# A change to a kernel

A Trainium2 kernel in raw Bass. Each change is traced through the code before it is run; then its result is given, and at the end why.

## The inputs

The reference program's inputs, by name, type and shape:

~~~text
x: float32 [12500, 64]
src: int32 [200000]
dst: int32 [200000]
edge_attr_64: float32 [200000, 64]
edge_weight1: float32 [200000, 1]
L0_gnn_We1: float32 [64, 64]
L0_gnn_be1: float32 [64]
L0_gnn_We2: float32 [64, 64]
L0_gnn_be2: float32 [64]
L0_gnn_Wn1: float32 [128, 128]
L0_gnn_bn1: float32 [128]
L0_gnn_Wn2: float32 [128, 64]
L0_gnn_bn2: float32 [64]
L0_gnn_Ws1: float32 [64, 64]
L0_gnn_bs1: float32 [64]
L0_gnn_Ws2: float32 [64, 64]
L0_gnn_bs2: float32 [64]
~~~

## The kernel

This version passes the check below.

~~~python
from contextlib import ExitStack
import numpy as np
import concourse.bass as bass
from concourse import mybir
from concourse.alu_op_type import AluOpType as ALU
F32 = mybir.dt.float32
BF16 = mybir.dt.bfloat16
I32 = mybir.dt.int32
U8 = mybir.dt.uint8
ACT = mybir.ActivationFunctionType
AX_X = mybir.AxisListType.X
LN2 = float(np.log(2.0))
P = 128
PAIR = 2 * P
QUAD = 2 * PAIR
W = 64
RING = 4
ARING = 16
EPS = 1e-5
def reached(i, n):
    return not isinstance(i, int) or i >= n
def steps(eng, first, last, peel, unroll, body, tail=0):
    start = first + peel
    assert start % unroll == 0
    stop = start + max(0, (last - tail - start) // unroll * unroll)
    for i in range(first, min(start, last)):
        body(i, i % unroll)
    if stop > start:
        with eng.Fori(start, stop - unroll + 1, unroll) as base:
            for u in range(unroll):
                body(base + u, u)
    for i in range(stop, last):
        body(i, i % unroll)
def per_ring(i, u, ring, count):
    if isinstance(i, int):
        return count * (i // ring + 1)
    return (i - u + ring) * (count // ring)
def gnn_layer(nc, x, src, dst, edge_attr, dist, We1, be1, We2, be2, Wn1, bn1, Wn2, bn2,
              Ws1, bs1, Ws2, bs2, out):
    N, D = x.shape
    E = src.shape[0]
    F = 2 * D
    assert D == 64 and F == P and N > P
    PB = 125
    NB = N // PB
    assert PB * NB == N and NB % 4 == 0
    NG = NB // 4
    NS = 5
    GS = NG // NS
    assert NS * GS == NG
    SB = -(-N // P)
    SB += SB % 2
    NQ = -(-E // QUAD)
    FULL = E // QUAD
    REM = E - FULL * QUAD
    REMP = REM - PAIR
    assert FULL == NQ - 1 and REMP > 0 and PAIR % REMP == 0 and REMP % 64 == 0
    NT = 4 * NQ
    RG = -(-NQ // P)
    RL = NQ - (RG - 1) * P
    assert RG > 1 and RL > 1
    def rows_of(g):
        return P if g < RG - 1 else RL
    with ExitStack() as ctx:
        ctx.enter_context(nc.allow_non_contiguous_dma(reason="small tables"))
        def sb(name, shape, dt=F32):
            return ctx.enter_context(nc.sbuf_tensor(name, shape, dt))
        def sem(name):
            return ctx.enter_context(nc.semaphore(name))
        rel_tab = nc.dram_tensor("rel_tab", (RG * P, QUAD), U8, kind="Internal").ap()
        w_tab = nc.dram_tensor("w_tab", (1, RG * P * 2), I32, kind="Internal").ap()
        ident = sb("ident", [P, P])
        iota_i = sb("iota_i", [P, P], I32)
        iota_pi = sb("iota_pi", [P, 1], I32)
        iota_n = sb("iota_n", [P, P])
        iota_p = sb("iota_p", [P, 1])
        iota_w = sb("iota_w", [P, W], U8)
        ones_b = sb("ones_b", [P, P], BF16)
        shift = sb("shift", [P, 3, P])
        cutb = sb("cutb", [P, 1])
        we1 = sb("we1", [P, D])
        we2 = sb("we2", [P, P])
        wn1 = sb("wn1", [P, 2, F])
        wn2 = sb("wn2", [P, D])
        ws1 = sb("ws1", [P, D])
        ws2 = sb("ws2", [P, D])
        we2s = sb("we2s", [D, D])
        ws2m = sb("ws2m", [P, 1])
        be1c = sb("be1c", [P, 1])
        bn1c = sb("bn1c", [P, 1])
        bs1c = sb("bs1c", [P, 1])
        neg_b = sb("neg_b", [P, 3])
        bs2r = sb("bs2r", [P, D])
        bmean = sb("bmean", [P, 1])
        brow = sb("brow", [P, 2, D])
        bsum = sb("bsum", [P, 2, 4, D])
        brow1 = sb("brow1", [P, QUAD], BF16)
        brow2 = sb("brow2", [P, QUAD], BF16)
        biasb = sb("biasb", [P, QUAD], BF16)
        rows_i = sb("rows_i", [P, 2, RG, QUAD], I32)
        rows_d = sb("rows_d", [P, RG, QUAD])
        rel_u8 = sb("rel_u8", [P, RG, QUAD], U8)
        dmin = sb("dmin", [P, RG, 2])
        dmax = sb("dmax", [P, RG, 2])
        w_i = sb("w_i", [P, RG, 2], I32)
        w_all = sb("w_all", [1, NQ * 2], I32)
        srcT = sb("srcT", [P, NT], I32)
        relT = sb("relT", [P, NT])
        cutT = sb("cutT", [P, NT])
        spanmax = sb("spanmax", [P, 1])
        flagf = sb("flagf", [1, 2])
        flag_i = sb("flag_i", [1, 2], I32)
        acc = sb("acc", [P, SB * P])
        xs = sb("xs", [P, NB, D])
        xmean = sb("xmean", [P, NB])
        ea = sb("ea", [P, RING, 2, P])
        ga = sb("ga", [P, ARING, 2, 2, D])
        xw = sb("xw", [P, RING, D])
        xwT = sb("xwT", [D, 2, P])
        bw = sb("bw", [P, RING, F])
        relb = sb("relb", [P, RING, PAIR], U8)
        ohT = sb("ohT", [P, 2, PAIR])
        oh = sb("oh", [P, RING, 4, W])
        xe = sb("xe", [P, 2, 2, PAIR])
        lg = sb("lg", [P, 2, QUAD + PAIR])
        hid = sb("hid", [P, 2, QUAD + PAIR])
        gcut = sb("gcut", [P, PAIR])
        msg = sb("msg", [P, 2, 4, D])
        rows_f = [rows_i[:, 0].bitcast(F32), rows_i[:, 1].bitcast(F32), rows_d]
        w_bc = rows_i[:, 0].rearrange("p g e -> p (g e)")[:, 0:NQ * 2]
        dstT = rows_i[:, 1].rearrange("p g e -> p (g e)")[:, 0:NT].bitcast(F32)
        dst_i = rows_d[:, :, :].rearrange("p g e -> p (g e)")[:, 0:NT].bitcast(I32)
        gen_flat = sb("gen_flat", [P, 10 * P])
        gen_oh = gen_flat[:, 0:8 * P].rearrange("p (k t w) -> p k t w", k=2, w=P)
        gen_idx = gen_flat[:, 8 * P:8 * P + 8].bitcast(I32)
        gen_rel = gen_flat[:, 9 * P:9 * P + 8].rearrange("p (k t) -> p k t", k=2)
        sq = sb("sq", [P, 2, 4, D])
        svar, rstd, rsq, rcor = (sb(n, [P, NB]) for n in ("svar", "rstd", "rsq", "rcor"))
        ps = ctx.enter_context(nc.psum_tensor("ps", [P, 8, 512], F32))
        ps_xe, ps_w, ps_hg, ps_s = (ps[:, b, :] for b in (4, 5, 6, 7))
        ps_b = ps_s[:, P:2 * P]
        ld_src = [sem(f"ld_src{k}") for k in range(2)]
        ld_dst, ld_dist, ld_x, ld_wn, ld_w, ld_bd, ld_b = (sem(n) for n in (
            "ld_dst", "ld_dist", "ld_x", "ld_wn", "ld_w", "ld_bd", "ld_b"))
        zeroed, rows_zeroed, consts, iotas, iota_f, dve_chain = (sem(n) for n in (
            "zeroed", "rows_zeroed", "consts", "iotas", "iota_f", "dve_chain"))
        src_rows, rel_rows, row_t, row_e = (sem(n) for n in ("src_rows", "rel_rows", "row_t", "row_e"))
        rel_ready, rel_stored, rel_begun, w_ready, w_stored, w_loaded = (sem(n) for n in (
            "rel_ready", "rel_stored", "rel_begun", "w_ready", "w_stored", "w_loaded"))
        span_ready, span_t, flag_ready = sem("span_ready"), sem("span_t"), sem("flag_ready")
        acc_zeroed, shifted, bias_mm, bias_ready = (sem(n) for n in ("acc_zeroed", "shifted", "bias_mm", "bias_ready"))
        w_t, w_e, b_mm, b_e = (sem(n) for n in ("w_t", "w_e", "b_mm", "b_e"))
        s_ea = [sem(f"s_ea{k}") for k in range(RING)]
        s_ga = [sem(f"s_ga{k}") for k in range(ARING)]
        s_xw = [sem(f"s_xw{k}") for k in range(RING)]
        s_rel = [sem(f"s_rel{k}") for k in range(RING)]
        xe_t, xe_e, oht_b, oh_b, z_mm, n_abs, e_abs, n_exp, e_exp, z_ln, hid_b, hg_mm, gc_b, msg_b, sc_mm, flushed = (
            sem(n) for n in ("xe_t", "xe_e", "oht_b", "oh_b", "z_mm", "n_abs", "e_abs", "n_exp", "e_exp", "z_ln", "hid_b",
                             "hg_mm", "gc_b", "msg_b", "sc_mm", "flushed"))
        g_wbc, g_dst, g_idx, g_begun, g_a, g_rel, g_src = (sem(n) for n in (
            "g_wbc", "g_dst", "g_idx", "g_begun", "g_a", "g_rel", "g_src"))
        g_oh, g_mm, g_add = ([sem(f"{n}{k}") for k in range(2)] for n in ("g_oh", "g_mm", "g_add"))
        x_sum, x_two, xc_ready = sem("x_sum"), sem("x_two"), sem("xc_ready")
        h_mm, h_abs, h_exp, h_ln, h_b, y_mm, y_add, y_sq, y_sum, y_out, s_out = (sem(n) for n in (
            "h_mm", "h_abs", "h_exp", "h_ln", "h_b", "y_mm", "y_add", "y_sq", "y_sum", "y_out", "s_out"))
        block = ctx.enter_context(nc.Block())
        def row(v):
            return v.rearrange("(a f) -> a f", a=1)
        def col(v):
            return v.rearrange("(f a) -> f a", a=1)
        def general_of(eng):
            eng.wait_ge(flag_ready, 1)
            return eng.value_load(flag_i[0:1, 0:1], min_val=0, max_val=1)
        N_DST = 4
        XCOLS = 3 * RG
        @block.sync
        def _(sp):
            def load_tail(t, to, done):
                sp.dma_start(to[0:RL - 1, RG - 1, :],
                             t[(RG - 1) * P * QUAD:FULL * QUAD].rearrange("(r e) -> r e", e=QUAD)).then_inc(done, 16)
                sp.dma_start(to[RL - 1:RL, RG - 1, 0:PAIR],
                             t[FULL * QUAD:FULL * QUAD + PAIR].rearrange("(r e) -> r e", r=1)).then_inc(done, 16)
                sp.dma_start(to[RL - 1:RL, RG - 1, PAIR:QUAD].rearrange("r (k e) -> r k e", e=REMP),
                             t[FULL * QUAD + PAIR:E].rearrange("(r e) -> r e", r=1).unsqueeze(1).broadcast_to(
                                 [1, PAIR // REMP, REMP])).then_inc(done, 16)
            def head(t, g0, g1):
                return t[g0 * P * QUAD:g1 * P * QUAD].rearrange("(g p e) -> p g e", p=P, e=QUAD)
            ed = dist.rearrange("e a -> (e a)")
            sp.dma_start(rows_i[:, 0, 0:1, :], head(src, 0, 1)).then_inc(ld_src[0], 16)
            sp.dma_start(rows_i[:, 1, 0:RG - 1, :], head(dst, 0, RG - 1)).then_inc(ld_dst, 16)
            sp.wait_ge(rows_zeroed, 1)
            load_tail(dst, rows_i[:, 1], ld_dst)
            def load_ea(q, u):
                if reached(q, RING):
                    sp.wait_ge(xe_t, q - (RING - 1))
                if isinstance(q, int) and q == NQ - 1:
                    full = edge_attr[q * QUAD:q * QUAD + PAIR, :].rearrange("(p j) d -> p (j d)", j=2)
                    sp.dma_start(ea[:, u, 0, :], full).then_inc(s_ea[u], 16)
                    part = edge_attr[q * QUAD + PAIR:E, :].rearrange("(p j) d -> p (j d)", j=2)
                    sp.dma_start(ea[0:REMP // 2, u, 1, :], part).then_inc(s_ea[u], 16)
                else:
                    quad = edge_attr[bass.ds(q * QUAD, QUAD), :]
                    sp.dma_start(ea[:, u, :, :], quad.rearrange("(k p j) d -> p k (j d)", p=P, j=2)).then_inc(s_ea[u], 16)
            def load_rel(q, u):
                if reached(q, RING):
                    sp.wait_ge(oht_b, q - (RING - 1))
                    sp.sem_inc(rel_begun, 1)
                for k in range(2):
                    pair = rel_tab[bass.ds(q, 1), k * PAIR:(k + 1) * PAIR]
                    sp.dma_start(relb[k * W:(k + 1) * W, u, :], pair.broadcast_to([W, PAIR])).then_inc(s_rel[u], 16)
            def load_xw(q, u, firsts):
                if reached(q, RING):
                    sp.wait_ge(w_t, q - (RING - 1))
                for k in range(2):
                    sp.dma_start(xw[k * W:(k + 1) * W, u, :], x[bass.ds(firsts[k], W), :]).then_inc(s_xw[u], 16)
            for q in range(RING):
                load_ea(q, q)
            sp.dma_start(rows_f[2][:, 0:RG - 1, :], head(ed, 0, RG - 1)).then_inc(ld_dist, 16)
            load_tail(ed, rows_f[2], ld_dist)
            sp.dma_start(rows_i[:, 0, 1:RG - 1, :], head(src, 1, RG - 1)).then_inc(ld_src[1], 16)
            load_tail(src, rows_i[:, 0], ld_src[1])
            def load_x():
                xv = x.rearrange("(p b) d -> p b d", b=NB)
                for n in range(NS):
                    blocks = slice(4 * GS * n, 4 * GS * (n + 1))
                    sp.dma_start(xs[0:PB, blocks, :], xv[:, blocks, :]).then_inc(ld_x, 16)
            sp.wait_ge(w_loaded, 16)
            sp.wait_ge(rel_stored, 16)
            def fast_step(q, u):
                if isinstance(q, int):
                    firsts = [sp.value_load(w_all[0:1, q * 2 + k:q * 2 + k + 1], min_val=0, max_val=N - W)
                              for k in range(2)]
                else:
                    _, firsts = nc.values_load_multi_w_load_instructions(
                        w_all[0:1, bass.ds(q * 2, 2)], engines=(mybir.EngineType.SP,), min_val=0, max_val=N - W)
                load_rel(q, u)
                load_xw(q, u, firsts)
                if reached(q, RING):
                    load_ea(q, u)
            def general_step(q, u):
                if reached(q, 1):
                    sp.wait_ge(g_a, q * 128)
                sp.wait_ge(g_dst, 3)
                sp.dma_start(gen_idx[:, 0:4], srcT[:, bass.ds(q * 4, 4)]).then_inc(g_idx, 16)
                sp.dma_start(gen_idx[:, 4:8], dst_i[:, bass.ds(q * 4, 4)]).then_inc(g_idx, 16)
                if reached(q, RING):
                    load_ea(q, u)
            general = general_of(sp)
            with sp.If(general):
                sp.wait_ge(g_src, 1)
                sp.dma_start(w_bc, w_tab[:, 0:NQ * 2].broadcast_to([P, NQ * 2])).then_inc(g_wbc, 16)
                load_x()
                steps(sp, 0, NQ, RING, RING, general_step, tail=1)
            with sp.Else():
                for q in range(RING):
                    fast_step(q, q)
                load_x()
                steps(sp, RING, NQ, 0, RING, fast_step, tail=1)
            ov = out.rearrange("(p b) d -> p b d", b=NB)
            for n in range(NS):
                blocks = slice(4 * GS * n, 4 * GS * (n + 1))
                sp.wait_ge(y_out, n + 1)
                sp.dma_start(ov[:, blocks, :], xs[0:PB, blocks, :]).then_inc(s_out, 16)
            sp.wait_ge(s_out, 16 * NS)
        @block.gpsimd
        def _(pool):
            pool.memset(ident[:, :], 0.0).then_inc(consts, 1)
            pool.wait_ge(consts, 1)
            pool.affine_select(out=ident[:, :], in_=ident[:, :], compare_op=ALU.not_equal, fill=1.0,
                               base=0, pattern=[[-1, P]], channel_multiplier=1).then_inc(consts, 1)
            pool.iota(iota_i[:, :], pattern=[[1, P]], base=0, channel_multiplier=0).then_inc(iotas, 1)
            pool.iota(iota_pi[:, :], pattern=[[1, 1]], base=0, channel_multiplier=1).then_inc(iotas, 1)
            def gather_rows(to, idx, done):
                for t in range(4):
                    pool.indirect_dma_start(to[:, t % 2, t // 2, :], None, x,
                                            bass.IndirectOffsetOnAxis(ap=idx[:, t:t + 1], axis=0)).then_inc(done, 16)
            def fast_step(q):
                if q % P == 0:
                    pool.wait_ge(row_e, 1 if q == 0 else 2 * RG + q // P + 1)
                if q >= ARING:
                    pool.wait_ge(xe_t, q - (ARING - 1))
                gather_rows(ga[:, q % ARING], srcT[:, 4 * q:4 * q + 4], s_ga[q % ARING])
            def general_step(q, u):
                pool.wait_ge(g_idx, q * 32 + 32)
                if reached(q, 1):
                    pool.wait_ge(xe_t, q)
                pool.sem_inc(g_begun, 1)
                gather_rows(ga[:, 0], gen_idx[:, 0:4], g_a)
                gather_rows(ga[:, 1], gen_idx[:, 4:8], g_a)
            for q in range(ARING):
                fast_step(q)
            general = general_of(pool)
            with pool.If(general):
                for q in range(ARING):
                    pool.wait_ge(s_ga[q], 64)
                pool.wait_ge(g_src, 1)
                steps(pool, 0, NQ, RING, RING, general_step, tail=1)
            with pool.Else():
                for q in range(ARING, NQ):
                    fast_step(q)
        @block.tensor
        def _(pe):
            pe.wait_ge(consts, 2)
            def transpose_rows(k, g, n):
                rows = rows_of(g)
                if n >= 2:
                    pe.wait_ge(row_e, n - 1)
                for t in range(4):
                    first = (t // 2) * PAIR + t % 2
                    mm = pe.transpose(ps[:, 6 + n % 2, t * P:t * P + rows],
                                      rows_f[k][0:rows, g, first:first + PAIR - 1:2], ident[0:rows, 0:rows])
                mm.then_inc(row_t, 1)
            pe.wait_ge(src_rows, 1)
            transpose_rows(0, 0, 0)
            pe.wait_ge(span_ready, 1)
            pe.transpose(ps[0:1, 5, 0:P], spanmax[:, 0:1], ident[:, :]).then_inc(span_t, 1)
            pe.wait_ge(rel_rows, 1)
            for g in range(RG):
                transpose_rows(1, g, 1 + g)
            pe.wait_ge(ld_dist, 64)
            for g in range(RG):
                transpose_rows(2, g, RG + 1 + g)
            pe.wait_ge(src_rows, 2)
            for g in range(1, RG):
                transpose_rows(0, g, 2 * RG + g)
            pe.wait_ge(ld_w, 16 * 10)
            pe.wait_ge(row_e, XCOLS)
            pe.wait_ge(shifted, 1)
            pe.matmul(ps[:, 7, 0:D], shift[:, 0, :], wn2[:, :], start=True, stop=True)
            pe.matmul(ps[:, 7, D:2 * D], shift[0:D, 1, :], we2s[:, :], start=True, stop=True)
            pe.matmul(ps[:, 7, 2 * D:3 * D], shift[0:D, 2, :], ws2[0:D, :], start=True, stop=True).then_inc(bias_mm, 1)
            pe.wait_ge(bias_ready, 1)
            pe.wait_ge(ld_bd, 16 * 4)
            pe.wait_ge(ld_wn, 64)
            def window_landed(q, u):
                pe.wait_ge(s_xw[u], per_ring(q, u, RING, 32))
                if reached(q, 1):
                    pe.wait_ge(w_e, q)
            def window_turned(u):
                pe.transpose(ps_w[0:D, 0:P], xw[:, u, :], ident[:, :]).then_inc(w_t, 1)
            def transposes(q, v):
                u = v % RING
                pe.wait_ge(s_ea[u], per_ring(q, u, RING, 16) + (16 if isinstance(q, int) and q == NQ - 1 else 0))
                pe.wait_ge(s_ga[v], per_ring(q, v, ARING, 64))
                if reached(q, 1):
                    pe.wait_ge(xe_e, q)
                for k in range(2):
                    pe.transpose(ps_xe[:, k * P:(k + 1) * P], ea[:, u, k, :], ident[:, :])
                for j in range(2):
                    mm = pe.transpose(ps_xe[:, PAIR + j * P:PAIR + (j + 1) * P],
                                      ga[:, v, j, :, :].rearrange("p k d -> p (k d)"), ident[:, :])
                mm.then_inc(xe_t, 1)
            def window_share(q, u):
                pe.wait_ge(w_e, q + 1)
                if reached(q, 1):
                    pe.wait_ge(b_e, q)
                if reached(q, 5):
                    pe.wait_ge(flushed, q - 4)
                pe.matmul(ps_b, xwT[:, u % 2, :], wn1[0:D, 1, :], start=True, stop=True).then_inc(b_mm, 1)
            def gates_in(u, slot):
                for j in range(2):
                    half = slice(j * D, (j + 1) * D)
                    for k in range(2):
                        mm = pe.matmul(ps[k * D:(k + 1) * D, 2 * (u % 2) + j, PAIR:PAIR + P], we1[half, :],
                                       xe[half, slot, 0, k * P:(k + 1) * P], start=True, stop=True)
                return mm
            def front(q, u):
                pe.wait_ge(xe_e, q + 1)
                if reached(q, 2):
                    pe.wait_ge(hid_b, q - 1)
                pe.wait_ge(oht_b, q + 1)
                pe.wait_ge(b_e, q + 1)
                for end in range(2):
                    for k in range(2):
                        half = slice(k * D, (k + 1) * D)
                        weights, rows = (wn1[half, 0, :], xe[half, u % 2, 1, :]) if end == 0 else (bw[half, u, :], ohT[half, u % 2, :])
                        pe.matmul(ps[:, 2 * (u % 2) + k, 0:PAIR], weights, rows,
                                  start=(end == 0), stop=(end == 1), skip_group_check=True)
                gates_in(u, u % 2).then_inc(z_mm, 1)
            def mid(q, u):
                pe.wait_ge(hid_b, q + 1)
                if reached(q, 1):
                    pe.wait_ge(msg_b, q)
                pe.matmul(ps_hg[:, :], ones_b[:, :], biasb[:, :], start=True, stop=False, skip_group_check=True)
                for t in range(4):
                    pe.matmul(ps_hg[:, t * D:(t + 1) * D], hid[:, u % 2, t * P:(t + 1) * P], wn2[:, :],
                              start=False, stop=False, skip_group_check=True)
                gates = ps_hg[:, PAIR:2 * PAIR].rearrange("p (k j d) -> p k j d", k=2, j=2)
                for j in range(2):
                    mm = pe.matmul(gates[:, :, j, :], hid[:, u % 2, QUAD + j * P:QUAD + (j + 1) * P],
                                   we2[:, :].rearrange("p (k d) -> p k d", k=2),
                                   start=False, stop=(j == 1), skip_group_check=True)
                mm.then_inc(hg_mm, 1)
            def back(q, u):
                pe.wait_ge(oh_b, q + 1)
                pe.wait_ge(msg_b, q + 1)
                if reached(q, 1):
                    pe.wait_ge(flushed, q)
                for j in range(2):
                    for k in range(2):
                        mm = pe.matmul(ps_s[k * D:(k + 1) * D, 0:W], msg[:, u % 2, 2 * k + j, :],
                                       oh[:, u, 2 * k + j, :], start=(j == 0), stop=(j == 1))
                mm.then_inc(sc_mm, 1)
            def fast_step(s, v):
                known = isinstance(s, int)
                u = v % RING
                if known and s == 0:
                    for q in range(3):
                        window_landed(q, q)
                        window_turned(q)
                        if q < 2:
                            window_share(q, q)
                    transposes(0, 0)
                if not known or s < NQ:
                    front(s, u)
                if not known or s + 3 < NQ:
                    window_landed(s + 3, (u + 3) % RING)
                if not known or s + 1 < NQ:
                    transposes(s + 1, (v + 1) % ARING)
                if not known or s + 3 < NQ:
                    window_turned((u + 3) % RING)
                if not known or s + 2 < NQ:
                    window_share(s + 2, (u + 2) % RING)
                if not known or s >= 2:
                    back(s - 2, (u - 2) % RING)
                if not known or 1 <= s <= NQ:
                    mid(s - 1, (u - 1) % RING)
            def general_step(q, u):
                pe.wait_ge(s_ea[u], per_ring(q, u, RING, 16) + (16 if isinstance(q, int) and q == NQ - 1 else 0))
                pe.wait_ge(g_a, q * 128 + 128)
                if reached(q, 1):
                    pe.wait_ge(xe_e, q)
                for k in range(2):
                    pe.transpose(ps_xe[:, k * P:(k + 1) * P], ea[:, u, k, :], ident[:, :])
                for end in range(2):
                    for j in range(2):
                        mm = pe.transpose(ps[:, 4 + end, PAIR + j * P:PAIR + (j + 1) * P],
                                          ga[:, end, j, :, :].rearrange("p k d -> p (k d)"), ident[:, :])
                mm.then_inc(xe_t, 1)
                pe.wait_ge(xe_e, q + 1)
                if reached(q, 2):
                    pe.wait_ge(hid_b, q - 1)
                for end in range(2):
                    for k in range(2):
                        half = slice(k * D, (k + 1) * D)
                        pe.matmul(ps[:, 2 * (u % 2) + k, 0:PAIR], wn1[half, end, :], xe[half, end, 1, :],
                                  start=(end == 0), stop=(end == 1), skip_group_check=True)
                gates_in(u, 0).then_inc(z_mm, 1)
                mid(q, u)
                with pe.Fori(0, SB // 2) as b:
                    for k in range(2):
                        pe.wait_ge(msg_b, q + 1)
                        pe.wait_ge(g_oh[k], q * (SB // 2) + b + 1)
                        pe.wait_ge(g_add[1 - k], q * (SB // 2) + b + 1)
                        for t in range(4):
                            mm = pe.matmul(ps_s[0:D, 0:P], msg[:, u % 2, t, :], gen_oh[:, k, t, :],
                                           start=(t == 0), stop=(t == 3))
                        mm.then_inc(g_mm[k], 1)
            general = general_of(pe)
            with pe.If(general):
                steps(pe, 0, NQ, RING, RING, general_step, tail=1)
            with pe.Else():
                steps(pe, 0, NQ + 2, ARING, ARING, fast_step, tail=4)
            accv = acc[:, 0:N].rearrange("f (p b) -> f b p", b=NB)
            def node_hidden(k, u):
                if reached(k, 2):
                    pe.wait_ge(h_b, k - 1)
                for h in range(2):
                    mm = pe.matmul(ps[h * D:(h + 1) * D, u, 0:2 * PB].rearrange("f (b p) -> f b p", b=2),
                                   ws1[:, :], accv[:, bass.ds(k * 4 + 2 * h, 2), :],
                                   start=True, stop=True)
                mm.then_inc(h_mm, 1)
            def node_out(k, u):
                pe.wait_ge(h_b, k + 1)
                if reached(k, 2):
                    pe.wait_ge(y_add, k - 1)
                for c in range(2):
                    for h in range(2):
                        half = slice(h * D, (h + 1) * D)
                        mm = pe.matmul(ps[0:PB, 4 + 2 * u + h, c * D:(c + 1) * D],
                                       hid[half, u, c * PB:(c + 1) * PB], ws2[half, :], start=True, stop=True)
                mm.then_inc(y_mm, 1)
            pe.wait_ge(flushed, NQ)
            node_hidden(0, 0)
            for k in range(1, NG + 1):
                if k < NG:
                    node_hidden(k, k % 2)
                node_out(k - 1, (k - 1) % 2)
        @block.scalar
        def _(act):
            act.preload_act_table_set("sigmoid_and_others")
            def evacuate_rows(to, g, n):
                act.wait_ge(row_t, n + 1)
                rows = rows_of(g)
                tv = to[:, 4 * P * g:4 * (P * g + rows)].rearrange("p (r t) -> p t r", t=4)
                pv = ps[:, 6 + n % 2, :].rearrange("p (t r) -> p t r", t=4)[:, :, 0:rows]
                return tv, pv
            tv, pv = evacuate_rows(srcT, 0, 0)
            act.copy(tv, pv).then_inc(row_e, 1)
            for r in range(2):
                for h in range(2):
                    act.dma_start(wn1[r * D:(r + 1) * D, h, :], Wn1[h * D:(h + 1) * D, :]).then_inc(ld_wn, 16)
            act.wait_ge(zeroed, 1)
            for h in range(2):
                half = slice(h * D, (h + 1) * D)
                act.dma_start(we1[half, :], We1).then_inc(ld_bd, 16)
                act.dma_start(we2[half, half], We2).then_inc(ld_bd, 16)
            act.dma_start(wn2[:, :], Wn2).then_inc(ld_w, 16)
            act.dma_start(we2s[:, :], We2).then_inc(ld_w, 16)
            act.dma_start(bn1c[:, :], col(bn1)).then_inc(ld_w, 16)
            for h in range(2):
                half = slice(h * D, (h + 1) * D)
                act.dma_start(be1c[half, :], col(be1)).then_inc(ld_w, 16)
                act.dma_start(bs1c[half, :], col(bs1)).then_inc(ld_w, 16)
                act.dma_start(ws1[half, :], Ws1).then_inc(ld_w, 16)
                if h == 0:
                    act.dma_start(ws2[half, :], Ws2).then_inc(ld_w, 16)
            act.dma_start(ws2[D:P, :], Ws2).then_inc(ld_b, 16)
            for h, v in enumerate((bn2, be2)):
                act.dma_start(brow[:, h, :], row(v).broadcast_to([P, D])).then_inc(ld_b, 16)
            act.dma_start(bs2r[:, :], row(bs2).broadcast_to([P, D])).then_inc(ld_b, 16)
            act.wait_ge(iotas, 2)
            act.copy(iota_n[:, :], iota_i[:, :]).then_inc(iota_f, 1)
            act.copy(iota_w[:, :], iota_i[:, 0:W]).then_inc(iota_f, 1)
            for h in range(2):
                ins = act.activation(iota_p[h * W:(h + 1) * W, :], iota_pi[h * W:(h + 1) * W, :], ACT.Copy, bias=float(-W * h))
            ins.then_inc(iota_f, 1)
            act.wait_ge(w_ready, 1)
            act.dma_start(w_tab.rearrange("a (g p c) -> p (a g) c", p=P, c=2), w_i[:, :, :]).then_inc(w_stored, 16)
            act.wait_ge(rel_ready, 1)
            act.dma_start(rel_tab.rearrange("(g p) e -> p g e", p=P), rel_u8[:, :, :]).then_inc(rel_stored, 16)
            for g in range(RG):
                tv, pv = evacuate_rows(relT, g, 1 + g)
                act.copy(tv, pv).then_inc(row_e, 1)
            act.wait_ge(w_stored, 16)
            act.dma_start(w_all[:, :], w_tab[:, 0:NQ * 2]).then_inc(w_loaded, 16)
            for r in range(RG):
                tv, pv = evacuate_rows(cutT, r, RG + 1 + r)
                act.activation(tv, pv, ACT.Sigmoid, bias=cutb[:, 0:1], scale=-5.0).then_inc(row_e, 1)
            act.preload_act_table_set("natural_log_exp_and_others")
            for r in range(1, RG):
                tv, pv = evacuate_rows(srcT, r, 2 * RG + r)
                act.copy(tv, pv).then_inc(row_e, 1)
            act.wait_ge(ld_w, 16 * 10)
            def evacuate(q, u):
                act.wait_ge(xe_t, q + 1)
                if reached(q, 2):
                    act.wait_ge(z_mm, q - 1)
                act.copy(xe[:, u % 2, :, :].rearrange("p h e -> p (h e)"), ps_xe[:, :]).then_inc(xe_e, 1)
            def sizes(q, u):
                act.wait_ge(z_mm, q + 1)
                if reached(q, 2):
                    act.wait_ge(hid_b, q - 1)
                z = ps[:, 2 * (u % 2):2 * (u % 2) + 2, :]
                act.activation(lg[:, u % 2, 0:QUAD].rearrange("p (k e) -> p k e", k=2), z[:, :, 0:PAIR],
                               ACT.Abs, bias=bn1c[:, 0:1]).then_inc(n_abs, 1)
                act.activation(lg[:, u % 2, QUAD:QUAD + PAIR].rearrange("p (j e) -> p j e", j=2), z[:, :, PAIR:PAIR + P],
                               ACT.Abs, bias=be1c[:, 0:1]).then_inc(e_abs, 1)
            def logs(q, u):
                ln_n, ln_e = lg[:, u % 2, 0:QUAD], lg[:, u % 2, QUAD:QUAD + PAIR]
                act.wait_ge(n_abs, q + 1)
                act.activation(ln_n, ln_n, ACT.Exp, scale=-1.0).then_inc(n_exp, 1)
                act.wait_ge(e_abs, q + 1)
                act.activation(ln_e, ln_e, ACT.Exp, scale=-1.0).then_inc(e_exp, 1)
                act.wait_ge(n_exp, q + 1)
                act.activation(ln_n, ln_n, ACT.Ln, bias=1.0)
                act.wait_ge(e_exp, q + 1)
                act.activation(ln_e, ln_e, ACT.Ln, bias=1.0).then_inc(z_ln, 1)
            def fast_step(q, u):
                if isinstance(q, int) and q == 0:
                    evacuate(0, 0)
                sizes(q, u)
                if not isinstance(q, int) or q + 1 < NQ:
                    evacuate(q + 1, (u + 1) % RING)
                logs(q, u)
            def general_step(q, u):
                act.wait_ge(xe_t, q + 1)
                act.copy(xe[:, 0, :, :].rearrange("p h e -> p (h e)"), ps_xe[:, :])
                act.copy(xe[:, 1, 1, :], ps_w[:, PAIR:2 * PAIR]).then_inc(xe_e, 1)
                sizes(q, u)
                logs(q, u)
            general = general_of(act)
            with act.If(general):
                steps(act, 0, NQ, RING, RING, general_step, tail=1)
            with act.Else():
                steps(act, 0, NQ, RING, RING, fast_step, tail=1)
            def node_log(k, u):
                act.wait_ge(h_mm, k + 1)
                if reached(k, 2):
                    act.wait_ge(h_b, k - 1)
                part = lg[:, u, 0:2 * PB]
                act.activation(part, ps[:, u, 0:2 * PB], ACT.Abs, bias=bs1c[:, 0:1]).then_inc(h_abs, 1)
                act.wait_ge(h_abs, k + 1)
                act.activation(part, part, ACT.Exp, scale=-1.0).then_inc(h_exp, 1)
                act.wait_ge(h_exp, k + 1)
                act.activation(part, part, ACT.Ln, bias=1.0).then_inc(h_ln, 1)
            def node_square(k, u):
                act.wait_ge(y_add, k + 1)
                if reached(k, 2):
                    act.wait_ge(y_sum, k - 1)
                act.activation(sq[0:PB, u, :, :], xs[0:PB, bass.ds(k * 4, 4), :], ACT.Square).then_inc(y_sq, 1)
            def node_step(k, u):
                known = isinstance(k, int)
                if not known or k < NG:
                    node_log(k, u)
                if not known or k >= 1:
                    node_square(k - 1, 1 - u)
            steps(act, 0, NG + 1, 4, 2, node_step, tail=1)
        @block.vector
        def _(dve):
            chain = [0]
            def link(ins):
                chain[0] += 1
                ins.then_inc(dve_chain, 1)
                dve.wait_ge(dve_chain, chain[0])
            dve.memset(rows_i[:, 1, RG - 1, :], 0).then_inc(rows_zeroed, 1)
            dve.memset(cutb[:, :], 17.5)
            dve.memset(we1[:, :], 0.0)
            dve.memset(we2[:, :], 0.0)
            dve.memset(biasb[:, :], 0.0)
            dve.memset(ones_b[:, :], 1.0)
            dve.memset(shift[:, :, :], -LN2).then_inc(zeroed, 1)
            dve.wait_ge(ld_src[0], 16)
            dve.tensor_copy(rows_f[0][:, 0, :], rows_i[:, 0, 0, :]).then_inc(src_rows, 1)
            dve.wait_ge(ld_dst, 16 * N_DST)
            link(dve.tensor_copy(rows_f[1][:, :, :], rows_i[:, 1, :, :]))
            drows = rows_f[1][:, :, :].rearrange("p g (k e) -> p g k e", k=2)
            dve.tensor_reduce(dmax[:, :, :], drows, AX_X, ALU.max)
            link(dve.tensor_reduce(dmin[:, :, :], drows, AX_X, ALU.min))
            link(dve.tensor_scalar(dmin[:, :, :], dmin[:, :, :], float(N - W), None, ALU.min))
            dve.tensor_copy(w_i[:, :, :], dmin[:, :, :]).then_inc(w_ready, 1)
            link(dve.tensor_tensor(dmax[:, :, :], dmax[:, :, :], dmin[:, :, :], ALU.subtract))
            dve.tensor_reduce(spanmax[:, :], dmax[:, :, :].rearrange("p g c -> p (g c)"), AX_X,
                              ALU.max).then_inc(span_ready, 1)
            dve.tensor_tensor(drows, drows, dmin[:, :, :].unsqueeze(3).broadcast_to([P, RG, 2, PAIR]),
                              ALU.subtract).then_inc(rel_rows, 1)
            dve.wait_ge(rel_rows, 1)
            for k in range(2):
                ins = dve.tensor_copy(rel_u8[:, :, k * PAIR:(k + 1) * PAIR].rearrange("p g (j e) -> p g j e", j=2),
                                      rows_f[1][:, :, k * PAIR:(k + 1) * PAIR].rearrange("p g (e j) -> p g j e", j=2))
            ins.then_inc(rel_ready, 1)
            dve.wait_ge(span_t, 1)
            link(dve.tensor_reduce(flagf[0:1, 0:1], ps[0:1, 5, 0:P], AX_X, ALU.max))
            dve.tensor_scalar(flag_i[0:1, 0:1], flagf[0:1, 0:1], W - 0.5, None, ALU.is_gt).then_inc(flag_ready, 1)
            dve.wait_ge(ld_src[1], 16 * 4)
            dve.tensor_copy(rows_f[0][:, 1:RG - 1, :], rows_i[:, 0, 1:RG - 1, :])
            dve.tensor_copy(rows_f[0][0:RL, RG - 1, :], rows_i[0:RL, 0, RG - 1, :]).then_inc(src_rows, 1)
            dve.memset(acc[:, :], 0.0).then_inc(acc_zeroed, 1)
            dve.wait_ge(ld_w, 16 * 10)
            for n, b in enumerate((bn1c, be1c, bs1c)):
                dve.tensor_scalar(neg_b[:, n:n + 1], b[:, :], -1.0, None, ALU.mult)
                ins = dve.tensor_scalar(shift[:, n, :], shift[:, n, :], b[:, 0:1], None, ALU.add)
            ins.then_inc(shifted, 1)
            dve.wait_ge(bias_mm, 1)
            dve.wait_ge(ld_b, 16 * 4)
            link(dve.tensor_tensor(brow[:, :, :].rearrange("p h d -> p (h d)"), ps[:, 7, 0:2 * D],
                                   brow[:, :, :].rearrange("p h d -> p (h d)"), ALU.add))
            link(dve.tensor_tensor(bs2r[:, :], ps[:, 7, 2 * D:3 * D], bs2r[:, :], ALU.add))
            link(dve.tensor_copy(bsum[:, :, :, :], brow[:, :, :].unsqueeze(2).broadcast_to([P, 2, 4, D])))
            bflat = bsum[:, :, :, :].rearrange("p h k d -> p (h k d)")
            link(dve.tensor_copy(brow1[:, :], bflat))
            link(dve.tensor_tensor(bflat, bflat, brow1[:, :], ALU.subtract))
            link(dve.tensor_copy(brow2[:, :], bflat))
            link(dve.tensor_tensor(bflat, bflat, brow2[:, :], ALU.subtract))
            dve.tensor_copy(biasb[0:1, :], brow1[0:1, :])
            dve.tensor_copy(biasb[32:33, :], brow2[32:33, :])
            dve.tensor_copy(biasb[64:65, :], bflat[64:65, :]).then_inc(bias_ready, 1)
            link(dve.tensor_reduce(bmean[:, :], bs2r[:, :], AX_X, ALU.add))
            link(dve.tensor_scalar(bmean[:, :], bmean[:, :], 1.0 / D, None, ALU.mult))
            dve.tensor_scalar(bs2r[:, :], bs2r[:, :], bmean[:, 0:1], None, ALU.subtract)
            link(dve.tensor_reduce(ws2m[:, :], ws2[:, :], AX_X, ALU.add))
            link(dve.tensor_scalar(ws2m[:, :], ws2m[:, :], 1.0 / D, None, ALU.mult))
            link(dve.tensor_scalar(ws2[:, :], ws2[:, :], ws2m[:, 0:1], None, ALU.subtract))
            dve.wait_ge(iota_f, 3)
            dve.wait_ge(row_e, XCOLS)
            for p0, p1 in ((REMP // 2, 64), (64, P)):
                if p0 < p1:
                    link(dve.memset(cutT[p0:p1, NT - 2:NT], 0.0))
            def quad_cols(q):
                return bass.ds(q * 4, 4)
            def pick(q, u):
                dve.wait_ge(s_rel[u], per_ring(q, u, RING, 32))
                if reached(q, 2):
                    dve.wait_ge(z_mm, q - 1)
                dve.tensor_scalar(ohT[:, u % 2, :], relb[:, u, :], iota_p[:, 0:1], None,
                                  ALU.is_equal).then_inc(oht_b, 1)
            def window_turned(q, u):
                dve.wait_ge(w_t, q + 1)
                if reached(q, 2):
                    dve.wait_ge(b_mm, q - 1)
                dve.tensor_copy(xwT[:, u % 2, :], ps_w[0:D, 0:P]).then_inc(w_e, 1)
            def window_share(q, u):
                dve.wait_ge(b_mm, q + 1)
                if reached(q, RING):
                    dve.wait_ge(z_mm, q - (RING - 1))
                if reached(q, 4):
                    dve.wait_ge(sc_mm, q - 3)
                dve.tensor_copy(bw[:, u, :], ps_b).then_inc(b_e, 1)
            def one_hot(q, u):
                if reached(q, RING):
                    dve.wait_ge(sc_mm, q - (RING - 1))
                for t in range(4):
                    ins = dve.tensor_scalar(oh[:, u, t, :], iota_w[:, :], relT[:, bass.ds(q * 4 + t, 1)], None, ALU.is_equal)
                ins.then_inc(oh_b, 1)
            def hidden(q, u):
                dve.wait_ge(z_ln, q + 1)
                if reached(q, 2):
                    dve.wait_ge(hg_mm, q - 1)
                dve.scalar_tensor_tensor(
                    out=hid[:, u % 2, 0:QUAD].rearrange("p (k e) -> p k e", k=2),
                    in0=ps[:, 2 * (u % 2):2 * (u % 2) + 2, 0:PAIR], scalar=neg_b[:, 0:1],
                    in1=lg[:, u % 2, 0:QUAD].rearrange("p (k e) -> p k e", k=2), op0=ALU.max, op1=ALU.add)
                dve.scalar_tensor_tensor(
                    out=hid[:, u % 2, QUAD:QUAD + PAIR].rearrange("p (j e) -> p j e", j=2),
                    in0=ps[:, 2 * (u % 2):2 * (u % 2) + 2, PAIR:PAIR + P], scalar=neg_b[:, 1:2],
                    in1=lg[:, u % 2, QUAD:QUAD + PAIR].rearrange("p (j e) -> p j e", j=2), op0=ALU.max, op1=ALU.add).then_inc(hid_b, 1)
            def message(q, u, scattered=sc_mm):
                dve.wait_ge(hg_mm, q + 1)
                dve.tensor_tensor(gcut[:, :].rearrange("p (t d) -> p t d", d=D),
                                  ps_hg[:, PAIR:2 * PAIR].rearrange("p (t d) -> p t d", d=D),
                                  cutT[:, quad_cols(q)].unsqueeze(2).broadcast_to([P, 4, D]),
                                  ALU.mult).then_inc(gc_b, 1)
                dve.wait_ge(gc_b, q + 1)
                if scattered is not None:
                    if reached(q, 2):
                        dve.wait_ge(scattered, q - 1)
                dve.tensor_tensor(msg[:, u % 2, :, :].rearrange("p t d -> p (t d)"), ps_hg[:, 0:PAIR],
                                  gcut[:, :], ALU.mult).then_inc(msg_b, 1)
            firsts = [None] * 2
            def flush(q, u):
                if isinstance(q, int):
                    firsts[:] = [dve.value_load(w_all[0:1, q * 2 + k:q * 2 + k + 1], min_val=0, max_val=N - W)
                                 for k in range(2)]
                else:
                    _, firsts[:] = nc.values_load_multi_w_load_instructions(
                        w_all[0:1, bass.ds(q * 2, 2)], engines=(mybir.EngineType.DVE,), min_val=0, max_val=N - W)
                dve.wait_ge(sc_mm, q + 1)
                if reached(q, 1):
                    dve.wait_ge(flushed, q)
                for k in range(2):
                    half = slice(k * D, (k + 1) * D)
                    ins = dve.tensor_tensor(acc[half, bass.ds(firsts[k], W)], acc[half, bass.ds(firsts[k], W)],
                                            ps_s[half, 0:W], ALU.add)
                ins.then_inc(flushed, 1)
            def fast_step(s, u):
                known = isinstance(s, int)
                if known and s == 0:
                    window_turned(0, 0)
                    window_share(0, 0)
                    window_turned(1, 1)
                    window_share(1, 1)
                    window_turned(2, 2)
                    pick(0, 0)
                    pick(1, 1)
                    one_hot(0, 0)
                if not known or 1 <= s <= NQ:
                    hidden(s - 1, (u - 1) % RING)
                if not known or s + 3 < NQ:
                    window_turned(s + 3, (u + 3) % RING)
                if not known or s + 2 < NQ:
                    pick(s + 2, (u + 2) % RING)
                if not known or s + 1 < NQ:
                    one_hot(s + 1, (u + 1) % RING)
                if not known or s + 2 < NQ:
                    window_share(s + 2, (u + 2) % RING)
                if not known or s >= 2:
                    flush(s - 2, (u - 2) % RING)
                if not known or 1 <= s <= NQ:
                    message(s - 1, (u - 1) % RING)
            def center(k):
                dve.tensor_reduce(xmean[0:PB, bass.ds(k * 4, 4)], xs[0:PB, bass.ds(k * 4, 4), :], AX_X,
                                  ALU.add).then_inc(x_sum, 1)
                dve.wait_ge(x_sum, k + 1)
                dve.scalar_tensor_tensor(out=xs[0:PB, bass.ds(k * 4, 4), :], in0=xs[0:PB, bass.ds(k * 4, 4), :],
                                         scalar=2.0, in1=bs2r[0:PB, :].unsqueeze(1).broadcast_to([PB, 4, D]),
                                         op0=ALU.mult, op1=ALU.add).then_inc(x_two, 1)
                dve.wait_ge(x_two, k + 1)
                dve.scalar_tensor_tensor(
                    out=xs[0:PB, bass.ds(k * 4, 4), :],
                    in0=xmean[0:PB, bass.ds(k * 4, 4)].unsqueeze(2).broadcast_to([PB, 4, D]),
                    scalar=-2.0 / D, in1=xs[0:PB, bass.ds(k * 4, 4), :], op0=ALU.mult, op1=ALU.add).then_inc(xc_ready, 1)
            def general_step(q, u):
                hidden(q, u)
                message(q, u, None)
                link2 = q * (SB // 2)
                dve.tensor_copy(gen_rel[:, 0, :], dstT[:, quad_cols(q)]).then_inc(g_rel, 1)
                with dve.Fori(0, SB // 2) as b:
                    for k in range(2):
                        done = q * SB + b * 2 + k + 1 + q
                        dve.wait_ge(g_rel, done)
                        dve.tensor_tensor(gen_oh[:, k, :, :], iota_n[:, :].unsqueeze(1).broadcast_to([P, 4, P]),
                                          gen_rel[:, k, :].unsqueeze(2).broadcast_to([P, 4, P]),
                                          ALU.is_equal).then_inc(g_oh[k], 1)
                        dve.tensor_scalar(gen_rel[:, 1 - k, :], gen_rel[:, k, :], float(P), None,
                                          ALU.subtract).then_inc(g_rel, 1)
                        dve.wait_ge(g_mm[k], link2 + b + 1)
                        dve.wait_ge(g_add[1 - k], link2 + b + 1)
                        cols = bass.ds((b * 2 + k) * P, P)
                        dve.tensor_tensor(acc[0:D, cols], acc[0:D, cols], ps_s[0:D, 0:P],
                                          ALU.add).then_inc(g_add[k], 1)
                dve.memset(flagf[0:1, 1:2], 0.0).then_inc(flushed, 1)
            dve.wait_ge(acc_zeroed, 1)
            dve.wait_ge(w_loaded, 16)
            general = general_of(dve)
            with dve.If(general):
                dve.memset(flagf[0:1, 1:2], 0.0).then_inc(g_src, 1)
                dve.wait_ge(g_wbc, 16)
                for k in range(2):
                    dve.tensor_tensor(dstT.rearrange("p (q k j) -> p q k j", k=2, j=2)[:, :, k],
                                      relT[:, :].rearrange("p (q k j) -> p q k j", k=2, j=2)[:, :, k],
                                      w_bc.rearrange("p (q c) -> p q c", c=2)[:, :, k:k + 1].broadcast_to([P, NQ, 2]),
                                      ALU.add).then_inc(g_dst, 1)
                dve.wait_ge(g_dst, 2)
                dve.tensor_copy(dst_i, dstT).then_inc(g_dst, 1)
                dve.memset(flagf[0:1, 1:2], 0.0).then_inc(g_add[1], 1)
                steps(dve, 0, NQ, RING, RING, general_step, tail=1)
                dve.wait_ge(ld_x, 16 * NS)
                for k in range(NG):
                    center(k)
            with dve.Else():
                for s in range(RING):
                    fast_step(s, s)
                dve.wait_ge(ld_x, 16 * NS)
                with dve.Fori(1, NG + 1) as k:
                    for u in range(RING):
                        fast_step(k * RING + u, u)
                    center(k - 1)
                steps(dve, (NG + 1) * RING, NQ + 2, 0, RING, fast_step, tail=4)
            def node_hidden(k):
                u = k % 2
                dve.wait_ge(h_ln, k + 1)
                if k >= 2:
                    dve.wait_ge(y_mm, k - 1)
                dve.scalar_tensor_tensor(out=hid[:, u, 0:2 * PB], in0=ps[:, u, 0:2 * PB], scalar=neg_b[:, 2:3],
                                         in1=lg[:, u, 0:2 * PB], op0=ALU.max, op1=ALU.add).then_inc(h_b, 1)
            def node_add(k):
                blocks = slice(4 * k, 4 * k + 4)
                dve.wait_ge(y_mm, k + 1)
                dve.wait_ge(xc_ready, k + 1)
                xv = xs[0:PB, blocks, :].rearrange("p (h c) d -> p h (c d)", h=2)
                dve.tensor_tensor(xv, ps[0:PB, 4 + 2 * (k % 2):6 + 2 * (k % 2), 0:2 * D], xv, ALU.add).then_inc(y_add, 1)
            def node_sum(k):
                dve.wait_ge(y_sq, k + 1)
                dve.tensor_reduce(svar[0:PB, 4 * k:4 * k + 4], sq[0:PB, k % 2, :, :], AX_X, ALU.add).then_inc(y_sum, 1)
            def node_scale(n):
                blocks = slice(4 * GS * n, 4 * GS * (n + 1))
                v, y, a, c = (t[0:PB, blocks] for t in (svar, rstd, rsq, rcor))
                dve.wait_ge(y_sum, GS * (n + 1))
                link(dve.tensor_scalar(v, v, 1.0 / D, EPS, ALU.mult, ALU.add))
                link(dve.tensor_scalar(y.bitcast(I32), v.bitcast(I32), -0.5, float(0x5f3759df), ALU.mult, ALU.add))
                for _ in range(3):
                    link(dve.scalar_tensor_tensor(out=a, in0=y, scalar=-0.5, in1=y, op0=ALU.mult, op1=ALU.mult))
                    link(dve.tensor_tensor(c, a, v, ALU.mult))
                    link(dve.scalar_tensor_tensor(out=y, in0=c, scalar=1.5, in1=y, op0=ALU.add, op1=ALU.mult))
                for g in range(GS * n, GS * (n + 1)):
                    mine = slice(4 * g, 4 * g + 4)
                    ins = dve.tensor_tensor(xs[0:PB, mine, :], xs[0:PB, mine, :],
                                            rstd[0:PB, mine].unsqueeze(2).broadcast_to([PB, 4, D]), ALU.mult)
                ins.then_inc(y_out, 1)
            for k in range(NG + 2):
                if k < NG:
                    node_hidden(k)
                if 1 <= k <= NG:
                    node_add(k - 1)
                if k >= 2:
                    node_sum(k - 2)
                    if (k - 1) % GS == 0:
                        node_scale((k - 1) // GS - 1)
_INS = ["x", "src", "dst", "edge_attr_64", "edge_weight1"] + [
    "L0_gnn_" + n for n in ("We1", "be1", "We2", "be2", "Wn1", "bn1", "Wn2", "bn2", "Ws1", "bs1", "Ws2", "bs2")]
def kernel(**inputs):
    import numpy as _np
    import concourse.bacc as _bacc
    from concourse import mybir as _mybir
    from concourse.bass_utils import run_bass_kernel_spmd as _run
    nc = _bacc.Bacc("TRN2", target_bir_lowering=False, num_devices=1)
    arrays, args = {}, []
    for name in _INS:
        a = _np.ascontiguousarray(inputs[name])
        arrays[f"in_{name}_dram"] = a
        args.append(nc.dram_tensor(f"in_{name}_dram", a.shape, _mybir.dt.from_np(a.dtype), kind="ExternalInput").ap())
    n, d = inputs["x"].shape
    out = nc.dram_tensor("out_0_dram", (n, d), _mybir.dt.float32, kind="ExternalOutput").ap()
    gnn_layer(nc, *args, out)
    r = _run(nc, [arrays], core_ids=[0])
    return r.results[0]["out_0_dram"]
~~~

## The check

Each version is built for the chip and then run in the instruction-level simulator with its race detector on. The run must end, and the outputs must be finite and agree with the reference within bounds. A version can fail by a data race, a semaphore race, a deadlock, NaN or inf, wrong values, a read of memory that it has not written, or a refusal by the build. The simulator fills memory that was never written with NaN and refuses most reads of bytes that still belong to an earlier tile.

## Change 1, to the kernel above

~~~diff
--- before.py
+++ after.py
@@ -74,7 +74,6 @@
         iota_pi = sb("iota_pi", [P, 1], I32)
         iota_n = sb("iota_n", [P, P])
         iota_p = sb("iota_p", [P, 1])
-        iota_w = sb("iota_w", [P, W], U8)
         ones_b = sb("ones_b", [P, P], BF16)
         shift = sb("shift", [P, 3, P])
         cutb = sb("cutb", [P, 1])
@@ -139,6 +138,7 @@
         ps = ctx.enter_context(nc.psum_tensor("ps", [P, 8, 512], F32))
         ps_xe, ps_w, ps_hg, ps_s = (ps[:, b, :] for b in (4, 5, 6, 7))
         ps_b = ps_s[:, P:2 * P]
+        ps_iota = ps_s[:, 3 * P:3 * P + W]
         ld_src = [sem(f"ld_src{k}") for k in range(2)]
         ld_dst, ld_dist, ld_x, ld_wn, ld_w, ld_bd, ld_b = (sem(n) for n in (
             "ld_dst", "ld_dist", "ld_x", "ld_wn", "ld_w", "ld_bd", "ld_b"))
@@ -521,7 +521,6 @@
             act.dma_start(bs2r[:, :], row(bs2).broadcast_to([P, D])).then_inc(ld_b, 16)
             act.wait_ge(iotas, 2)
             act.copy(iota_n[:, :], iota_i[:, :]).then_inc(iota_f, 1)
-            act.copy(iota_w[:, :], iota_i[:, 0:W]).then_inc(iota_f, 1)
             for h in range(2):
                 ins = act.activation(iota_p[h * W:(h + 1) * W, :], iota_pi[h * W:(h + 1) * W, :], ACT.Copy, bias=float(-W * h))
             ins.then_inc(iota_f, 1)
@@ -671,8 +670,9 @@
             link(dve.tensor_reduce(ws2m[:, :], ws2[:, :], AX_X, ALU.add))
             link(dve.tensor_scalar(ws2m[:, :], ws2m[:, :], 1.0 / D, None, ALU.mult))
             link(dve.tensor_scalar(ws2[:, :], ws2[:, :], ws2m[:, 0:1], None, ALU.subtract))
-            dve.wait_ge(iota_f, 3)
+            dve.wait_ge(iota_f, 2)
             dve.wait_ge(row_e, XCOLS)
+            link(dve.tensor_copy(ps_iota, iota_n[:, 0:W]))
             for p0, p1 in ((REMP // 2, 64), (64, P)):
                 if p0 < p1:
                     link(dve.memset(cutT[p0:p1, NT - 2:NT], 0.0))
@@ -699,9 +699,8 @@
             def one_hot(q, u):
                 if reached(q, RING):
                     dve.wait_ge(sc_mm, q - (RING - 1))
-                for t in range(4):
-                    ins = dve.tensor_scalar(oh[:, u, t, :], iota_w[:, :], relT[:, bass.ds(q * 4 + t, 1)], None, ALU.is_equal)
-                ins.then_inc(oh_b, 1)
+                dve.tensor_tensor(oh[:, u, :, :], ps_iota.unsqueeze(1).broadcast_to([P, 4, W]),
+                                  relT[:, quad_cols(q)].unsqueeze(2).broadcast_to([P, 4, W]), ALU.is_equal).then_inc(oh_b, 1)
             def hidden(q, u):
                 dve.wait_ge(z_ln, q + 1)
                 if reached(q, 2):
@@ -759,10 +758,10 @@
                     window_turned(s + 3, (u + 3) % RING)
                 if not known or s + 2 < NQ:
                     pick(s + 2, (u + 2) % RING)
+                if not known or s + 2 < NQ:
+                    window_share(s + 2, (u + 2) % RING)
                 if not known or s + 1 < NQ:
                     one_hot(s + 1, (u + 1) % RING)
-                if not known or s + 2 < NQ:
-                    window_share(s + 2, (u + 2) % RING)
                 if not known or s >= 2:
                     flush(s - 2, (u - 2) % RING)
                 if not known or 1 <= s <= NQ:
~~~

### Trace

1. The hunks, in order:
 - SBUF tensor `iota_w` (u8) goes.
 - `ps_iota = ps_s[:, 3*P:3*P+W]` is bank 7, fp32 columns 384..447.
 - The ScalarE copy into `iota_w` goes, with one `iota_f` increment.
 - VectorE waits `iota_f` 2 instead of 3, then copies `iota_n[:, 0:W]` to `ps_iota` under `link`.
 - `one_hot` becomes one `tensor_tensor` of [P,4,W] with a PSUM and an SBUF input, still one `oh_b` increment.
 - In VectorE's `fast_step`, `window_share(s+2)` moves ahead of `one_hot(s+1)`.

2. Count on `iota_f`: `act.copy(iota_n...)` gives 1. The loop over h makes two activations and only the last increments, so the total is 2. Does any other line wait on 3? None printed does. `iota_n` and `iota_p` are both complete at 2.

3. Legality: the copy writes fp32 to PSUM, a 4-byte dtype. `tensor_tensor` takes one PSUM input, `ps_iota`, and one SBUF input, `relT`; the Trainium skill's PSUM page allows VectorE at most one tensor input from PSUM. The shapes [P,4,64] agree in all three operands. `quad_cols(q)` is `bass.ds(q*4, 4)`, defined above `one_hot`.

4. Are the iota columns overwritten? The row transposes use bank `6 + n % 2` in all 512 columns. `row_e` gets 1 + RG + RG + (RG-1) = 3·RG = XCOLS, and VectorE waits for that before the copy, so all are written and evacuated. The bias matmuls take columns 0..191 and end before `bias_mm`. Later writers are `ps_s[...,0:W]` (0..63), `ps_b` (128..255), the general path (0..127) and `node_out` (0..127). None touches 384..447.

5. Do `start=True` matmuls in bank 7 erase the iota? They clear has_written bits over the bank, not data, and unnamed bytes stay readable by VectorE. No matmul accumulates onto 384..447. The values survive.

6. First write against PE: the first bank-7 write of the fast path is `window_share(0)`, which waits `w_e` 1. That is incremented by VectorE after the linked copy. Ordered. The link also makes the copy visible to later VectorE reads.

7. Deadlock from the swap? At step s VectorE waits `b_mm` s+3. PE's `window_share(s+2)` needs `w_e` s+3 (earlier in the same VectorE step), `b_e` s+2 (step s-1) and `flushed` s-2 (step s-1). PE work in front of it, `back(s-3)`, needs `oh_b` s-2 and `msg_b` s-2; `front(s)` needs `oht_b` s+1 and `b_e` s+1. For s=5: `oh_b` 3 comes from `one_hot(2)` at step 1. No cycle. At s = NQ-2 the share is skipped and `one_hot(NQ-1)` still runs.

8. Ring of `oh`: `one_hot(q)` waits `sc_mm` q-3, so slot q%4 was consumed by `back(q-4)`. Unchanged.

9. Bank 7 between PE and VectorE. `one_hot(s+1)` now reads it. Against PE `window_share(s+2)`: ordered by `b_mm` s+3, the purpose of the swap. Against `window_share(s+3)`: that needs `w_e` s+4, issued by VectorE after it. Against `back(s-2)`: this waits `oh_b` s-1, `msg_b` s-1 and `flushed` s-2, all reached by the end of VectorE step s-1, so it may run beside `one_hot(s+1)`. In the prologue `one_hot(0)` may also meet PE `window_share(2)`, which needs only `w_e` 3 plus `front(0)`'s waits.

10. Is that exposure new for the check? In the unchanged order, VectorE's `window_share(s+2)` read of `ps_b` is likewise unordered with `back(s-2)` writing columns 0..63 of the same bank. A detector ordering whole banks by semaphores alone would flag that version too. Bytes are disjoint here: 384..447 against 0..63 and 128..255. A detector that goes by simulated time stays possible: the copy used to follow four one-hot instructions, and now follows `pick` at once, closer to `back`'s matmuls. On the chip, same bank and quadrant at disjoint columns does collide, so this hazard is real.

11. Values: `iota_n` holds exact floats 0..63, `relT` holds whole numbers, and the output is 0/1 fp32. The result is the same. `node_out` reaches bank 7 only after `flushed` NQ, and all one-hots precede that.

12. Counts, data, legality and progress all close. The riskiest access is `one_hot`'s read of bank 7 beside `back`. Its bytes are protected by disjoint columns, and the read of `ps_b` already stands in the same relation to `back`. The forecast leans to a pass, with a bank conflict as the main alternative.

Verdict before the run: it passes the check (chance of passing: 60 in 100).

### Result

The version failed with a data race.

~~~text
PsumBankConflict: PSUM bank conflict (core 0): PE WRITE(ps) and the earlier DVE READ(ps) both use PSUM bank 7, partitions 0-31, and nothing orders them: the earlier instruction is DVE instruction #56 and engine PE is only synchronized with DVE instructions through #54.
Prior Instruction I-10196 : DVE TensorTensor out=[dt.float32@oh_set:[[1024, 128], [1, 256]]] in=[dt.float32@ps_set+3968:[[4096, 128], [0, 4], [1, 64]], dt.float32@relT_set:[[1564, 128], [1, 4], [0, 64]]] op=AluOpType.is_equal  update:S[oh_b]++1
Current Instruction I-6870 :  PE Matmult wait:S[b_e]>=2 out=[dt.float32@ps_set+3712:[[4096, 128], [1, 128]]] in=[dt.float32@wn1_set+128:[[256, 64], [1, 128]], dt.float32@xwT_set:[[256, 64], [1, 128]]] start_tensor_calc=True stop_tensor_calc=True tile_size=(64, 128) tile_position=(0, 0)  update:S[b_mm]++1
~~~

## Trying a fix

Step 9 found this pair: `one_hot(0)` reads bank 7 beside `window_share(2)`, whose `w_e` 3 and `b_e` 2 precede it. The same slip reaches `one_hot(1)` and `one_hot(2)` against shares 3 and 4, and `one_hot(NQ-1)` against `back(NQ-4)`. Shares need `oh_b`; `one_hot` needs `sc_mm` q-2.

~~~diff
--- before.py
+++ after.py
@@ -355,4 +355,6 @@
                 if reached(q, 1):
                     pe.wait_ge(b_e, q)
+                if reached(q, 2):
+                    pe.wait_ge(oh_b, q - 1)
                 if reached(q, 5):
                     pe.wait_ge(flushed, q - 4)
@@ -698,6 +700,6 @@
                 dve.tensor_copy(bw[:, u, :], ps_b).then_inc(b_e, 1)
             def one_hot(q, u):
-                if reached(q, RING):
-                    dve.wait_ge(sc_mm, q - (RING - 1))
+                if reached(q, 3):
+                    dve.wait_ge(sc_mm, q - 2)
                 dve.tensor_tensor(oh[:, u, :, :], ps_iota.unsqueeze(1).broadcast_to([P, 4, W]),
                                   relT[:, quad_cols(q)].unsqueeze(2).broadcast_to([P, 4, W]), ALU.is_equal).then_inc(oh_b, 1)
~~~

Share q now follows `one_hot(q-2)`, and `one_hot(q)` follows `back(q-3)`; the next `back` follows it through `oh_b` or `flushed`. The new risk is a wait cycle. `one_hot(q-2)` needs `back(q-5)`, issued a PE step before share q, and in the last quads `back(NQ-4)` needs only `oh_b` NQ-3. No cycle appears, and ring reuse keeps a stronger wait. An unseen bank 7 pair is what remains. Chance of passing: 88 in 100.

The patched version passed the check.

The run confirms that the two waits together pass the check; neither was tested alone, and the patched version was not run on a chip. The patch cures the fault and keeps the whole change. From q = 5 `flushed >= q - 4` already gives what `oh_b` adds. What is given up is PE's shares 2, 3 and 4 running beside `one_hot(0)`, `one_hot(1)` and `one_hot(2)`, and `one_hot(NQ-1)` running beside `back(NQ-4)`. The forecast's "needs only `oh_b` NQ-3" is false: `back` also waits for `msg_b` and `flushed`.

## Why change 1 failed

The rule, from the message and the Trainium skill's PSUM page, is to order accesses by bank and quadrant. Before the change `one_hot` read `iota_w` in SBUF, so none of its reads could meet a PE write there.

From q = 5, the wait `flushed >= q - 4` orders share q after the new read, since `flush(q-5)` follows `one_hot(q-2)` in one DVE step.

A chip is exposed too: the PSUM page measures a PE write overlapping a VectorE read of one bank and quadrant as `PSUM_COLLISION`, with wrong data read.

The trace in hindsight. The forecast before the run was wrong. Step 9 named the failing pair, "`one_hot(0)` may also meet PE `window_share(2)`", and step 12 dropped it. Its "only `w_e` 3 plus `front(0)`'s waits" leaves out the share's own wait for `b_e` 2, which does not cover `one_hot(0)` either.

Step 7 places `w_e` s+3 "earlier in the same VectorE step". That count comes from `window_turned(s+2)`, in step s-1 or, for s = 0, in the prologue, so its finding of no cycle is not harmed.

Step 9 also says that `window_share(s+3)` needs `w_e` s+4, "issued by VectorE after it". `window_turned(s+3)`, which gives that count, stands before `one_hot(s+1)` in `fast_step`. In the failing version only `flushed` orders that pair, and only for shares from 5 on.

Step 10 assumed that the old `ps_b` read was unordered with `back(s-2)`. DVE's `window_share` waits for `sc_mm` q-3, which for q = s+2 is s-1, so `back(s-2)` is complete. The supposed precedent did not exist. After the swap that wait covers `one_hot(s+1)` too, so step 9's claim that `back(s-2)` "may run beside `one_hot(s+1)`" holds only at s = NQ-2, where the share is skipped. The patched version closes that tail gap with its `sc_mm` wait.

Step 12 also relied on disjoint columns, although step 10 itself says that such columns collide on the chip.

To carry over. When a constant moves into a PSUM bank that PE keeps writing, list each PE write to that bank in a quadrant that the reads touch, and find the wait that orders it with every read, trying prologue trips below the `reached` thresholds and tail trips whose neighbours are skipped. Disjoint columns order nothing.
